# A change to a kernel

A Trainium2 kernel in Tile for eight cores. Each change is traced through the code before it is run; then its result is given, and at the end why.

## The inputs

From the reference program:

~~~python
kernel_name = 'mk_conv_preact_d2_conv_nchw8_9cf242'
_drawn_inputs = setup_float32
def setup_float32(seed: int = 0):
    np.random.seed(seed)
    _w = jnp.asarray
    def _rec_inputs():
        import jax
        import jax.numpy as jnp
        _gk = jax.random.key(0)
        x = -0.0001546 + 1 * jax.random.normal(jax.random.fold_in(_gk, 1), (8, 8, 1024, 1024), jnp.float32)
        return x
    x = _rec_inputs()
    def _L0_conv_setup():
        import jax, jax.numpy as jnp
        import numpy as np
        key = jax.random.key(0)
        k1, k2, k3 = jax.random.split(key, 3)
        x = jax.random.normal(k1, (16, 8, 1024, 1024), dtype=jnp.float32)
        weight = jax.random.normal(k2, (8, 8, 3, 3), dtype=jnp.float32) * 0.1
        bias = jax.random.normal(k3, (8,), dtype=jnp.float32) * 0.1
        return {'x': x, 'weight': weight, 'bias': bias}
    _L0_conv_all = _L0_conv_setup()
    _L0_conv_in = {k: v for k, v in _L0_conv_all.items() if k in ('weight', 'bias', )}
    del _L0_conv_all
    def _L1_conv_setup():
        import jax, jax.numpy as jnp
        import numpy as np
        import math
        B, C_IN, C_OUT = (32, 8, 8)
        H, W = (1024, 1024)
        KH, KW = (3, 3)
        STRIDE = 1
        PAD = 1
        key = jax.random.key(0)
        k1, k2, k3 = jax.random.split(key, 3)
        stdv = math.sqrt(1.0 / (C_IN * KH * KW))
        x = jax.random.normal(k1, (B, C_IN, H, W), dtype=jnp.float32)
        weight = jax.random.uniform(k2, (C_OUT, C_IN, KH, KW), dtype=jnp.float32, minval=-stdv, maxval=stdv)
        bias = jax.random.uniform(k3, (C_OUT,), dtype=jnp.float32, minval=-stdv, maxval=stdv)
        return {'input': x, 'weight': weight, 'bias': bias}
    _L1_conv_all = _L1_conv_setup()
    _L1_conv_in = {k: v for k, v in _L1_conv_all.items() if k in ('weight', 'bias', )}
    del _L1_conv_all
    return {
        "x": x,
        "L0_conv_weight": _L0_conv_in["weight"],
        "L0_conv_bias": _L0_conv_in["bias"],
        "L1_conv_weight": _L1_conv_in["weight"],
        "L1_conv_bias": _L1_conv_in["bias"],
    }
def setup_float32(seed=0):
    import zlib
    import numpy as np
    out = dict(_drawn_inputs(seed))
    spreads = {}
    factors = {}
    for name, (base, spread) in spreads.items():
        noise = np.random.default_rng([zlib.crc32(name.encode()), seed]).standard_normal(out[name].shape)
        drawn = base * np.exp(spread * noise) if base else spread * noise
        out[name] = jnp.asarray(drawn.astype(out[name].dtype))
    for name, factor in factors.items():
        out[name] = (out[name] * factor).astype(out[name].dtype)
    return out
def setup_inputs():
    return {k: jnp.asarray(v).astype(jnp.bfloat16) for k, v in setup_float32(0).items()}
~~~

## The kernel

This version passes the check below.

~~~python
import numpy as np
from concourse import mybir, bass
from concourse.libnrt import PhysicalAddress, get_dma_mask_from_physical, logical_to_physical_core_id
FP32 = mybir.dt.float32
BF16 = mybir.dt.bfloat16
ALU = mybir.AluOpType
ACTF = mybir.ActivationFunctionType
ENG = mybir.EngineType
NIMG, C, H, W = 8, 8, 1024, 1024
NBLK, RB = 11, 14
PITCH = W + 2
MAIN = RB * C
NARM = 512
EPS = 1e-5
SPACING = 145
TOP = {r: (SPACING * (r - 1) + 1) // 2 * 2 for r in range(1, 8)}
CUT = [0, 152, 294, 438, 584, 732, 878, 1024]
OWN = {r: (CUT[r - 1], CUT[r]) for r in range(1, 8)}
DEPTH = 7
SEQ = NIMG * NBLK
ACT_BLKS = (1, 3, 5, 7, 9)
DVE_BLKS = (0, 2, 4, 6, 8, 10)
ORDER = [1, 0] + list(range(2, NBLK))
FIRST = [1, 0, NBLK - 1] + list(range(2, NBLK - 1))
SPLIT = 7
NPC = 36
def input_shard_spec():
    return {}
def own_parts(rank, blk):
    lo, hi = OWN[rank]
    r0 = TOP[rank] + blk * RB
    a, b = max(lo, r0), min(hi, r0 + RB)
    return a, b, (a - r0) * C, (b - r0) * C
def store_order(i):
    order = []
    ranks = (1, 4, 5, 2, 3, 6, 7)
    if i == 0:
        free = {r: 0.0 for r in "LBA"}
        for k, b in enumerate(ORDER):
            for link, group in (("L", (1,)), ("B", (4, 5)), ("A", (2, 3, 6, 7))):
                size = sum(own_parts(r, b)[3] - own_parts(r, b)[2] for r in group) * 2.0 * PITCH
                free[link] = max(free[link], 1600.0 * k) + size / (434.0 if link == "L" else 216.0)
                order += [(free[link], ranks.index(r), r, k) for r in group]
    else:
        for r in ranks:
            rows = [own_parts(r, b)[1] - own_parts(r, b)[0] for b in ORDER]
            order += [(sum(rows[:k + 1]) / sum(rows), ranks.index(r), r, k) for k in range(NBLK)]
    return [(r, k) for _, _, r, k in sorted(order)]
def shared_consts():
    k = np.arange(128)
    row = np.where(k < 112, k // 8, np.where(k < 120, -1, 14))
    ch = k % 8
    rowmask = np.zeros((128, 3, RB), np.float32)
    for dy in range(3):
        for r in range(RB):
            rowmask[:, dy, r] = row == r + dy - 1
    ident = np.zeros((128, MAIN), np.float32)
    for m in range(MAIN):
        ident[m, m] = 1.0
    gsel = np.zeros((128, 128), np.float32)
    for g in range(4):
        gsel[g, :] = ch // 2 == g
    rep = np.zeros((128, 128), np.float32)
    for c in range(8):
        rep[c, :] = ch == c
    wide = np.concatenate([a.reshape(128, -1) for a in (rowmask, ident)], axis=1)
    return wide, np.concatenate([rep[0:8], gsel[0:8]], axis=1)
def core_consts():
    n = 2.0 * H * W
    pc = np.zeros((8, 128, NPC), np.float32)
    pc[:, :, 24:26] = 1.0
    for rank in TOP:
        for p in range(MAIN):
            g = (p % C) // 2
            own = [float(own_parts(rank, b)[2] <= p < own_parts(rank, b)[3]) for b in (0, NBLK - 1)]
            for seg, wt in enumerate((own[0], own[1], 3.0, NBLK - 5.0, len(DVE_BLKS) - 2.0, sum(own) + NBLK - 2.0)):
                pc[rank, p, seg * 4 + g] = wt * W / n
            pc[rank, p, 28 + g] = 1.0 / n
            pc[rank, p, 32 + g] = W / n
        if TOP[rank] == 0:
            pc[rank, 112:120, 24] = 0.0
        if TOP[rank] + NBLK * RB == H:
            pc[rank, 120:128, 25] = 0.0
    pc[:, :, 26:28] = 1.0 - pc[:, :, 24:26]
    return pc
def root_of(arm):
    rank = arm.logical % 8
    root = PhysicalAddress.from_phys(
        logical_to_physical_core_id(arm.logical - rank, arm.node_id_4, trn_type="TRN2"), node_id=arm.node_id_4)
    return rank, root
def kernel(tc, ins, outs):
    nc = tc.nc
    x, out = ins["x"], outs[0]
    pid = nc.partition_id()
    k = (pid + 6) % 7
    top = (k * SPACING + 1) // 2 * 2
    wide, few = shared_consts()
    wide_d = nc.inline_tensor(wide, name="wide_consts")
    few_d = nc.inline_tensor(few, name="few_consts")
    pc_d = nc.inline_tensor(core_consts(), name="core_consts")
    with tc.sbuf_pool(name="const", bufs=1) as cp, tc.sbuf_pool(name="img", bufs=1) as xp, \
            tc.sbuf_pool(name="landp", bufs=1) as lp:
        land = lp.tile([MAIN, 7, DEPTH, PITCH], BF16, name="land")
        T = [[cp.tile([4, 8, 2], FP32, name=f"T{w}_{i}") for i in range(NIMG)] for w in range(2)]
        XT = [xp.tile([128, NBLK, PITCH], BF16, name=f"X{j}") for j in range(4)]
        X = [XT[i % 4] for i in range(NIMG)]
        cst = cp.tile([128, wide.shape[1]], FP32, name="cst")
        fews = cp.tile([8, 256], FP32, name="fews")
        pcs = cp.tile([128, NPC], FP32, name="pcs")
        wt = [cp.tile([8, 73], BF16, name=f"wt{l}") for l in range(2)]
        zero = cp.tile([4, 2], FP32, name="zero")
        rowmask = cst[:, 0:42].rearrange("p (d r) -> p d r", d=3)
        ident = cst[:, 42:42 + MAIN]
        rep = fews[:, 0:128]
        gsel = fews[0:4, 128:256]
        G = pcs[0:MAIN, 0:24].rearrange("p (s g) -> p s g", s=6)
        def load(i):
            t = X[i]
            def block(b):
                nc.sync.dma_start(out=t[0:MAIN, b, 1:1 + W],
                                  in_=x[i, :, bass.ds(top + b * RB, RB), :].rearrange("c r w -> r c w"))
            for b in range(NBLK):
                block(b)
            nc.sync.dma_start(out=t[112:120, 0, 1:1 + W], in_=x[i, :, bass.ds((top + H - 1) % H, 1), :].rearrange("c r w -> c (r w)"))
            nc.sync.dma_start(out=t[112:120, 1:NBLK, 1:1 + W],
                              in_=x[i, :, bass.ds(top + RB - 1, 10 * RB), :].rearrange("c (b r) w -> c b r w", r=RB)[:, :, 0, :])
            nc.sync.dma_start(out=t[120:128, 0:NBLK - 1, 1:1 + W],
                              in_=x[i, :, bass.ds(top + RB, 10 * RB), :].rearrange("c (b r) w -> c b r w", r=RB)[:, :, 0, :])
            nc.sync.dma_start(out=t[120:128, NBLK - 1, 1:1 + W], in_=x[i, :, bass.ds((top + NBLK * RB) % H, 1), :].rearrange("c r w -> c (r w)"))
        nc.scalar.dma_start(out=fews[:], in_=few_d[:, :])
        nc.scalar.dma_start(out=cst[:], in_=wide_d[:, :])
        nc.gpsimd.dma_start(out=pcs[:], in_=pc_d[bass.ds(pid, 1), :, :].rearrange("o p f -> (o p) f"))
        for l in range(2):
            nc.gpsimd.dma_start(out=wt[l][:, 0:72].rearrange("i (o k) -> i o k", k=9), in_=ins[f"L{l}_conv_weight"].rearrange("o i h w -> i o (h w)"))
            nc.gpsimd.dma_start(out=wt[l][:, 72:73], in_=ins[f"L{l}_conv_bias"].rearrange("(c o) -> c o", o=1))
        load(0)
        nc.vector.memset(zero[:], 0.0)
        probe = cp.tile([4, 8, 2], FP32, name="probe")
        shared = [land[:], probe[:]] + [T[w][i][:] for w in range(2) for i in range(NIMG)]
        with tc.collective(replica_groups=[list(range(8))], shared_outs=shared, sems=3 * NIMG + 8 * DEPTH + 1) as cc:
            cc.wait_entry_barrier(synchronizes=shared)
            arr = cc.sems[2 * NIMG:2 * NIMG + 7 * DEPTH]
            cred = cc.sems[2 * NIMG + 7 * DEPTH:2 * NIMG + 8 * DEPTH]
            gone = cc.sems[2 * NIMG + 8 * DEPTH + 1:]
            def xchg(w, i, sl):
                return cc.remote_dma_broadcast_einops(T[w][i][:], sl[:], remote_sem=cc.sems[w * NIMG + i], repeat="R p f -> S p R f")
            def opening():
                inc = cc.remote_dma_broadcast_einops(probe[:], zero[:], remote_sem=cc.sems[2 * NIMG + 8 * DEPTH], repeat="R p f -> S p R f")
                cc.wait_inc(cc.sems[2 * NIMG + 8 * DEPTH], inc, acquire=[probe[:]])
            with tc.If(pid == 0) as cmp:
                opening()
                sink(tc, nc, cc, out, land, arr, cred, xchg, T, zero)
            with cmp.Else():
                with tc.sbuf_pool(name="small", bufs=3) as sp, tc.sbuf_pool(name="wconst", bufs=1) as wp, \
                        tc.psum_pool(name="pconv", bufs=3) as pp, tc.psum_pool(name="psm", bufs=2) as ps:
                    opening()
                    with tc.manual_schedule(engines={ENG.PE, ENG.DVE, ENG.Activation, ENG.Pool}):
                        worker(tc, nc, cc, locals())
def sink(tc, nc, cc, out, land, arr, cred, xchg, T, zero):
    for i in range(NIMG):
        for w in range(2):
            inc = xchg(w, i, zero)
            cc.wait_inc(cc.sems[w * NIMG + i], inc, acquire=[T[w][i][:]])
    for arm in tc.SwitchCoreId([ENG.Pool, ENG.SP, ENG.Activation], n=NARM):
        rank, root = root_of(arm)
        if rank:
            continue
        n = 0
        for i in range(NIMG):
            for r, k in store_order(i):
                b = ORDER[k]
                q = i * NBLK + k
                s = q % DEPTH
                phys = logical_to_physical_core_id(arm.logical + r, arm.node_id_4, trn_type="TRN2")
                m_in = get_dma_mask_from_physical(phys, root.phys)
                a0, a1, p0, p1 = own_parts(r, b)
                slot = land[p0:p1, r - 1, s, :]
                cc.wait_inc(arr[s * 7 + r - 1], bin(m_in).count("1"), acquire=[slot])
                eng = nc.sync if n % 2 == 0 else nc.scalar
                n += 1
                eng.dma_start(out=out[i, :, a0:a1, :].rearrange("c r w -> r c w"), in_=slot[:, 1:1 + W])
                if q + DEPTH < SEQ:
                    m_out = get_dma_mask_from_physical(root.phys, phys)
                    dst = PhysicalAddress.from_phys(phys, node_id=arm.node_id_4)
                    cc.remote_sem_update(cred[s], pid=dst.pnc, routing_id=dst.rid, dma_engine_mask=m_out & -m_out, release=[slot])
def worker(tc, nc, cc, env):
    cp, sp, wp, pp, ps = env["cp"], env["sp"], env["wp"], env["pp"], env["ps"]
    X, T, wt, pcs, land, G = (env[n] for n in ("X", "T", "wt", "pcs", "land", "G"))
    rowmask, gsel, rep, ident = (env[n] for n in ("rowmask", "gsel", "rep", "ident"))
    arr, cred, gone, load = env["arr"], env["cred"], env["gone"], env["load"]
    AX = mybir.AxisListType.X
    repb = wp.tile([8, 128], BF16, name="repb")
    junk = wp.tile([MAIN, W], BF16, name="junk")
    blank = wp.tile([128, 512], BF16, name="blank")
    one = wp.tile([128, 1], FP32, name="one")
    gb16 = wp.tile([MAIN, 4], BF16, name="gb16")
    sums = [wp.tile([4, 2], FP32, name=f"sums{j}") for j in range(2)]
    base, base_sum, bias_col, wexps = [], [], [], []
    ND, NA, NP = 2 * len(DVE_BLKS), len(ACT_BLKS), 2 * len(ACT_BLKS)
    def xchg(w, i, sl):
        inc = env["xchg"](w, i, sl)
        cc.wait_inc(cc.sems[w * NIMG + i], inc, acquire=[T[w][i][:]])
    def warm(n):
        d = ps.tile([128, 512], FP32, name="warm", tag="sm")
        for _ in range(n):
            nc.tensor.matmul(d[:], lhsT=blank[:, 0:128], rhs=blank[:], start=True, stop=True)
    def expand(l):
        wexp = ps.tile([128, 73], FP32, name="wexp", tag="sm")
        nc.tensor.matmul(wexp[:], lhsT=repb[:], rhs=wt[l][:], start=True, stop=True)
        we = wp.tile([128, 73], FP32, name=f"we{l}")
        nc.scalar.copy(out=we[:], in_=wexp[:])
        wexps.append(we)
    def build(l):
        w9 = wexps[l][:, 0:72].rearrange("p (o k) -> p o k", k=9)
        b_ = wp.tile([128, 3, RB, C], FP32, name=f"base{l}")
        tmp = wp.tile([128, 2, 3, RB, C], FP32, name="basetmp")
        bs = wp.tile([128, MAIN], FP32, name=f"bsum{l}")
        bf = b_[:].rearrange("p d r c -> p d (r c)")
        base.append(b_[:].rearrange("p d r c -> p (d r c)"))
        base_sum.append(bs)
        bias_col.append(wexps[l][0:MAIN, 72:73])
        def term(dy, dst):
            wv = w9[:, :, dy * 3:dy * 3 + 3].rearrange("p o d -> p d o")
            wv = wv.unsqueeze(2).to_broadcast([128, 3, RB, C])
            mv = rowmask[:, dy, :].unsqueeze(1).unsqueeze(3).to_broadcast([128, 3, RB, C])
            nc.gpsimd.tensor_tensor(out=dst, in0=wv, in1=mv, op=ALU.mult)
        def add(dst, a, b):
            nc.gpsimd.tensor_tensor(out=dst, in0=a, in1=b, op=ALU.add)
        yield term(0, b_[:])
        yield term(1, tmp[:, 0])
        yield term(2, tmp[:, 1])
        yield add(b_[:], b_[:], tmp[:, 0])
        yield add(b_[:], b_[:], tmp[:, 1])
        yield add(bs[:], bf[:, 0, :], bf[:, 1, :])
        yield add(bs[:], bs[:], bf[:, 2, :])
    def aggregate(A, s, bn, lo, hi):
        nc.vector.bn_aggr(out=A[:, s, 0:2], in_=bn[:, lo:hi, :].rearrange("p a b -> p (a b)"))
    def square(A, s):
        nc.vector.tensor_tensor(out=A[:, s, 2:3], in0=A[:, s, 0:1], in1=A[:, s, 0:1], op=ALU.mult)
    def accumulate(A, s):
        nc.vector.tensor_tensor(out=A[:, s, 1:2], in0=A[:, s, 1:2], in1=A[:, s, 2:3], op=ALU.add)
    class Stats1:
        def __init__(self, i):
            self.i = i
            self.bn = sp.tile([MAIN, 2 * len(DVE_BLKS), 6], FP32, name="bn1")
            self.A = sp.tile([MAIN, 3, 3], FP32, name="A1")
            self.B = sp.tile([MAIN, len(ACT_BLKS)], FP32, name="B1")
            self.total = sums[i % 2]
        def act(self, lo, hi):
            for j in range(lo, hi):
                nc.scalar.activation(out=junk[:], in_=X[self.i][0:MAIN, ACT_BLKS[j], 1:1 + W], func=ACTF.Square, scale=1.0 / 32.0,
                                     accum_out=self.B[:, j:j + 1])
        def pe(self, lo, hi):
            if lo == 0:
                self.acc = pp.tile([MAIN, W], FP32, name="acc")
            for j in range(lo, hi):
                nc.tensor.matmul(self.acc[0:4, 0:512], lhsT=gb16[:], rhs=X[self.i][0:MAIN, ACT_BLKS[j // 2], 1 + 512 * (j % 2):513 + 512 * (j % 2)],
                                 start=j == 0, stop=j == NP - 1)
        def reduce(self):
            nc.scalar.activation(out=junk[0:4, 0:512], in_=self.acc[0:4, 0:512], func=ACTF.Identity, accum_out=self.total[:, 0:1])
        def dve(self, lo, hi):
            last = 2 * len(DVE_BLKS) - 2
            for j in range(lo, hi):
                h = j % 2
                nc.vector.bn_stats(out=self.bn[:, j, :], in_=X[self.i][0:MAIN, DVE_BLKS[j // 2], 1 + 512 * h:513 + 512 * h])
                if j == last:
                    aggregate(self.A, 0, self.bn, 0, 2)
                    aggregate(self.A, 1, self.bn, 2, last)
            if hi == last + 2:
                square(self.A, slice(0, 2))
                aggregate(self.A, 2, self.bn, last, last + 2)
                accumulate(self.A, slice(0, 2))
        def finish(self):
            A, B = self.A, self.B
            square(A, slice(2, 3))
            pst = ps.tile([4, 2], FP32, name="pst1", tag="sm")
            mm = nc.tensor.matmul
            mm(pst[:], lhsT=ident[0:4, 0:4], rhs=self.total[:], start=True, stop=False)
            for j in range(len(ACT_BLKS)):
                mm(pst[:, 1:2], lhsT=pcs[0:MAIN, 32:36], rhs=B[:, j:j + 1], start=False, stop=False)
            mm(pst[:], lhsT=G[:, 0, :], rhs=A[:, 0, 0:2], start=False, stop=False)
            mm(pst[:], lhsT=G[:, 4, :], rhs=A[:, 1, 0:2], start=False, stop=False)
            mm(pst[:], lhsT=G[:, 1, :], rhs=A[:, 2, 0:2], start=False, stop=False)
            mm(pst[:, 1:2], lhsT=G[:, 1, :], rhs=A[:, 2, 2:3], start=False, stop=True)
            sl = sp.tile([4, 2], FP32, name="sl")
            nc.vector.tensor_copy(sl[:], pst[:])
            return sl
    class Norm:
        def __init__(self, w, i):
            self.w = w
            t = X[i]
            pb = ps.tile([128, 16], FP32, name="pb", tag="sm")
            nc.tensor.matmul(pb[:], lhsT=gsel, rhs=T[w][i][:].rearrange("p r s -> p (r s)"), start=True, stop=True)
            st = sp.tile([128, 2], FP32, name="st")
            nc.vector.tensor_reduce(out=st[:], in_=pb[:].rearrange("p (r s) -> p s r", s=2), axis=AX, op=ALU.add)
            mean = st[:, 0:1]
            v = sp.tile([128, 5], FP32, name="v")
            nc.vector.tensor_scalar(out=v[:, 1:2], in0=st[:, 1:2], scalar1=EPS, scalar2=None, op0=ALU.add)
            nc.vector.scalar_tensor_tensor(out=v[:, 0:1], in0=mean, scalar=mean, in1=st[:, 1:2], op0=ALU.mult, op1=ALU.min)
            std, rstd = v[:, 2:3], v[:, 3:4]
            nc.scalar.activation(out=std, in_=v[:, 0:1], func=ACTF.Sqrt, bias=v[:, 1:2], scale=-1.0)
            ad = sp.tile([128, 2], FP32, name="ad")
            nc.vector.tensor_scalar(out=ad[:], in0=pcs[:, 26:28], scalar1=mean, scalar2=None, op0=ALU.mult)
            nc.vector.reciprocal(out=rstd, in_=std)
            def pads(lo, hi):
                nc.vector.tensor_copy(t[:, lo:hi, 0:PITCH:PITCH - 1], mean.unsqueeze(2).to_broadcast([128, hi - lo, 2]))
            def edge(e):
                rows = t[96:128, e * (NBLK - 1), 1:1 + W]
                nc.vector.tensor_scalar(out=rows, in0=rows, scalar1=pcs[96:128, 24 + e:25 + e], scalar2=ad[96:128, e:e + 1],
                                        op0=ALU.mult, op1=ALU.add)
            pads(0, SPLIT - 2)
            self.wsc = sp.tile([128, 3, MAIN], BF16, name="wsc")
            b3 = base[w].rearrange("p (a b) -> p a b", a=3)
            nc.vector.tensor_scalar(out=self.wsc[:, 0, :], in0=b3[:, 0, :], scalar1=rstd, scalar2=None, op0=ALU.mult)
            nc.vector.scalar_tensor_tensor(out=self.wsc[:, 1, :], in0=b3[:, 1, :], scalar=rstd, in1=ident, op0=ALU.mult, op1=ALU.add)
            nc.vector.tensor_tensor(out=v[:, 4:5], in0=mean, in1=rstd, op=ALU.mult)
            nc.vector.tensor_scalar(out=self.wsc[:, 2, :], in0=b3[:, 2, :], scalar1=rstd, scalar2=None, op0=ALU.mult)
            self.mr = v[:, 4:5]
            self.bias = None
            edge(0)
            pads(SPLIT - 2, NBLK)
            self.late = lambda: edge(1)
        def finish(self):
            pbias = ps.tile([MAIN, 1], FP32, name="pbias", tag="sm")
            nc.tensor.matmul(pbias[:], lhsT=base_sum[self.w][:], rhs=self.mr, start=True, stop=True)
            self.b2 = sp.tile([MAIN, 2], FP32, name="bias")
            self.bias = self.b2[:, 0:1]
            nc.vector.tensor_tensor(out=self.bias, in0=bias_col[self.w], in1=pbias[:], op=ALU.subtract)
            self.late()
    def conv(i, b, nm, bn=None, split=0):
        t = X[i]
        acc = pp.tile([MAIN, W], FP32, name="acc")
        part = [acc[:, 0:512], acc[:, 512:W]]
        if split:
            tail = ps.tile([MAIN, 512], FP32, name="tail", tag="sm")
            part[1] = tail[:]
        def mms(h):
            for d in range(3):
                nc.tensor.matmul(part[h], lhsT=nm.wsc[:, d, :], rhs=t[:, b, 512 * h + d:512 * h + d + 512],
                                 start=d == 0, stop=d == 2)
        def stat(h):
            if bn is not None:
                nc.vector.bn_stats(out=bn[:, 2 * b + h, :], in_=part[h])
        def evac(lo, hi, src):
            nc.scalar.activation(out=t[0:MAIN, b, 1 + lo:1 + hi], in_=src, func=ACTF.Identity, bias=nm.bias, scale=1.0)
        mms(0)
        if nm.bias is None:
            nm.finish()
        if split:
            stat(0)
            mms(1)
            stat(1)
            evac(0, 512, part[0])
            evac(512, W, part[1])
        else:
            mms(1)
            stat(0)
            stat(1)
            evac(0, W, acc[:])
    def conv1(i, nm, extra, fill):
        bn = sp.tile([MAIN, 2 * NBLK, 6], FP32, name="bn2")
        A = sp.tile([MAIN, 4, 3], FP32, name="A2")
        gb = sp.tile([MAIN, 16], FP32, name="gb")
        last = NBLK - 1
        for k, b in enumerate(FIRST):
            conv(i, b, nm, bn, int(k == last))
            for step in extra.get(k, ()):
                step()
            if k == 1:
                nc.vector.tensor_scalar(out=gb[:], in0=pcs[0:MAIN, 0:16], scalar1=nm.bias, scalar2=2.0, op0=ALU.mult, op1=ALU.mult)
                nc.vector.tensor_tensor(out=nm.b2[:, 1:2], in0=nm.bias, in1=nm.bias, op=ALU.mult)
            if k == 3:
                aggregate(A, 0, bn, 0, 2)
            if k == 4:
                aggregate(A, 2, bn, 2 * last, 2 * last + 2)
            if k == last - 3:
                aggregate(A, 1, bn, 2, 2 * last - 6)
                halo(i, 0)
            if k == last - 2:
                square(A, slice(0, 3))
                accumulate(A, slice(0, 3))
        fill()
        aggregate(A, 3, bn, 2 * last - 6, 2 * last)
        square(A, slice(3, 4))
        pst = ps.tile([4, 2], FP32, name="pst2", tag="sm")
        mm = nc.tensor.matmul
        mm(pst[:], lhsT=G[:, 5, :], rhs=nm.b2[:], start=True, stop=False)
        for s, g in ((0, 0), (1, 3), (2, 1), (3, 2)):
            mm(pst[:, 1:2], lhsT=gb[:, 4 * g:4 * g + 4], rhs=A[:, s, 0:1], start=False, stop=False)
            mm(pst[:], lhsT=G[:, g, :], rhs=A[:, s, 0:2], start=False, stop=False)
        mm(pst[:, 1:2], lhsT=G[:, 2, :], rhs=A[:, 3, 2:3], start=False, stop=True)
        sl = sp.tile([4, 2], FP32, name="sl")
        nc.vector.tensor_copy(sl[:], pst[:])
        return sl
    def halo(i, part):
        t = X[i]
        top, bot = ((1, SPLIT - 1), (0, SPLIT - 2)) if part == 0 else ((SPLIT - 1, NBLK), (SPLIT - 2, NBLK - 1))
        nc.sync.dma_start(out=t[112:120, top[0]:top[1], 1:1 + W], in_=t[104:112, top[0] - 1:top[1] - 1, 1:1 + W])
        nc.sync.dma_start(out=t[120:128, bot[0]:bot[1], 1:1 + W], in_=t[0:8, bot[0] + 1:bot[1] + 1, 1:1 + W])
    def send(i, places):
        for arm in tc.SwitchCoreId([ENG.Pool], n=NARM):
            rank, root = root_of(arm)
            if not rank:
                continue
            mask = get_dma_mask_from_physical(arm.pa.phys, root.phys)
            lanes = bin(mask).count("1")
            for k in places:
                if k == 0 and i:
                    cc.wait_inc(gone[i - 1], lanes * NBLK, acquire_for_writing=[X[i - 1][:]], block_collective=True)
                if k == NBLK:
                    cc.wait_inc(gone[i], lanes * NBLK, block_collective=True)
                    continue
                b = ORDER[k]
                q = i * NBLK + k
                s = q % DEPTH
                if q >= DEPTH:
                    cc.wait_inc(cred[s], 1, block_collective=True)
                _, _, p0, p1 = own_parts(rank, b)
                cc.remote_dma(land[p0:p1, rank - 1, s, :], X[i][p0:p1, b, :], remote_sem=arr[s * 7 + rank - 1], local_sem=gone[i],
                              pid=root.pnc, routing_id=root.rid, dma_engine_mask=mask)
    nc.vector.memset(one[:], 1.0)
    nc.scalar.activation(out=one[:], in_=one[:], func=ACTF.Sqrt)
    nc.vector.memset(blank[:], 0.0)
    for j in range(2):
        nc.vector.memset(sums[j][:], 0.0)
    nc.vector.tensor_copy(repb[:], rep)
    s1 = Stats1(0)
    s1.dve(0, 3)
    s1.act(0, 2)
    warm(12)
    expand(0)
    expand(1)
    for _ in build(0):
        pass
    nc.vector.tensor_copy(gb16[:], pcs[0:MAIN, 28:32])
    s1.dve(3, ND)
    s1.act(2, NA)
    s1.pe(0, 6)
    warm(2)
    s1.pe(6, 8)
    warm(2)
    s1.pe(8, NP)
    s1.reduce()
    warm(3)
    xchg(0, 0, s1.finish())
    load(1)
    load(2)
    for _ in build(1):
        pass
    warm(4)
    n1 = Norm(0, 0)
    warm(4)
    s1 = Stats1(1)
    extra = {2: [lambda: s1.dve(0, 1)], 3: [lambda: s1.act(0, 1)], 4: [lambda: s1.dve(1, 2)], 6: [lambda: s1.act(1, 2)]}
    sl2 = conv1(0, n1, extra, lambda: s1.pe(0, 4))
    halo(0, 1)
    xchg(1, 0, sl2)
    load(3)
    for i in range(NIMG):
        nxt, ahead = i + 1 < NIMG, i + 2 < NIMG
        if i == 0:
            s1.act(2, 3)
            s1.dve(2, 4)
            s1.pe(4, NP)
            s1.reduce()
        elif ahead:
            s1.pe(4, NP)
        else:
            warm(4)
        n2 = Norm(1, i)
        warm(4)
        if i == 0:
            for k in range(0, 2):
                conv(i, ORDER[k], n2)
            send(i, range(0, 2))
            s1.dve(4, ND)
            s1.act(3, 4)
            conv(i, ORDER[2], n2)
            s1.act(4, NA)
            for k in range(3, 5):
                conv(i, ORDER[k], n2)
            xchg(0, 1, s1.finish())
            s1 = Stats1(2)
            s1.dve(0, ND)
            for k in range(5, NBLK):
                conv(i, ORDER[k], n2)
                if k in (5, 6, 8):
                    s1.act((5, 6, 8).index(k), (5, 6, 8).index(k) + 1)
                if k == 8:
                    n1 = Norm(0, 1)
            send(i, range(2, NBLK))
        else:
            for k in range(NBLK):
                conv(i, ORDER[k], n2)
                if i == 1 and k == 0:
                    s1.reduce()
                    xchg(0, 2, s1.finish())
                    s1 = Stats1(3)
                if ahead and i > 1 and k == 1:
                    s1.reduce()
                if ahead and k:
                    s1.dve(*((k - 1, k) if k < NBLK - 1 else (k - 1, ND)))
                    if 2 <= k < 2 + NA:
                        s1.act(k - 2, k - 1)
                if nxt and k == 7:
                    n1 = Norm(0, i + 1)
            if i == 1:
                s1.pe(0, NP)
                s1.reduce()
            send(i, range(0, NBLK))
            if i + 3 < NIMG:
                load(i + 3)
        if nxt:
            extra = {2: [lambda: s1.act(3, 4)], 5: [lambda: s1.act(4, 5)]} if i == 0 else {}
            later = Stats1(i + 3) if i and i + 3 < NIMG else None
            filler = s1 if i == 0 else later
            sl2 = conv1(i + 1, n1, extra, (lambda: filler.pe(0, 4)) if filler else (lambda: warm(4)))
            halo(i + 1, 1)
            xchg(1, i + 1, sl2)
            if i:
                if ahead:
                    xchg(0, i + 2, s1.finish())
                s1 = later
    send(NIMG - 1, [NBLK])
~~~

## The check

Each version is built for the chip and then run in the instruction-level simulator with its race detector on. The run must end, and the outputs must be finite and agree with the reference within bounds. A version can fail by a data race, a semaphore race, a deadlock, NaN or inf, wrong values, a read of memory that it has not written, or a refusal by the build. The simulator fills memory that was never written with NaN and refuses most reads of bytes that still belong to an earlier tile. Tile gives a tile its slot at its first write; tiles of one tag take their slots in the order in which the code first writes them, while other ready work may be reordered; a deadlock over slots is found when the kernel is built. The race detector takes semaphore waits and drains, with what follows from them, as order. Queue order serves between TensorE's matmuls and transposes, except in the row-tile case below; on another engine it does not order a compute instruction's write after an earlier compute instruction's read, whatever the distance. It also counts as data races, when nothing orders them, two engines on one PSUM bank and 32-partition quadrant, reads included; two matmuls from different row tiles of one tiling mode into one bank and quadrant; and two Pool instructions in which different Q7 cores both read or both write the same 16 partitions, the cores being counted from each operand's start partition. A wait on an engine's compute instruction covers its earlier compute instructions. Most reads of SBUF or PSUM bytes last written under another tensor's name are refused, padding included.

## Change 1, to the kernel above

~~~diff
--- before.py
+++ after.py
@@ -16,7 +16,7 @@
 TOP = {r: (SPACING * (r - 1) + 1) // 2 * 2 for r in range(1, 8)}
 CUT = [0, 152, 294, 438, 584, 732, 878, 1024]
 OWN = {r: (CUT[r - 1], CUT[r]) for r in range(1, 8)}
-DEPTH = 7
+DEPTH = 5
 SEQ = NIMG * NBLK
 ACT_BLKS = (1, 3, 5, 7, 9)
 DVE_BLKS = (0, 2, 4, 6, 8, 10)
@@ -137,16 +137,17 @@
         nc.vector.memset(zero[:], 0.0)
         probe = cp.tile([4, 8, 2], FP32, name="probe")
         shared = [land[:], probe[:]] + [T[w][i][:] for w in range(2) for i in range(NIMG)]
-        with tc.collective(replica_groups=[list(range(8))], shared_outs=shared, sems=3 * NIMG + 8 * DEPTH + 1) as cc:
+        with tc.collective(replica_groups=[list(range(8))], shared_outs=shared, sems=2 * NIMG + 8 * DEPTH + 5) as cc:
             cc.wait_entry_barrier(synchronizes=shared)
             arr = cc.sems[2 * NIMG:2 * NIMG + 7 * DEPTH]
             cred = cc.sems[2 * NIMG + 7 * DEPTH:2 * NIMG + 8 * DEPTH]
-            gone = cc.sems[2 * NIMG + 8 * DEPTH + 1:]
+            gone = cc.sems[2 * NIMG + 8 * DEPTH:2 * NIMG + 8 * DEPTH + 4]
+            ready = cc.sems[2 * NIMG + 8 * DEPTH + 4]
             def xchg(w, i, sl):
                 return cc.remote_dma_broadcast_einops(T[w][i][:], sl[:], remote_sem=cc.sems[w * NIMG + i], repeat="R p f -> S p R f")
             def opening():
-                inc = cc.remote_dma_broadcast_einops(probe[:], zero[:], remote_sem=cc.sems[2 * NIMG + 8 * DEPTH], repeat="R p f -> S p R f")
-                cc.wait_inc(cc.sems[2 * NIMG + 8 * DEPTH], inc, acquire=[probe[:]])
+                inc = cc.remote_dma_broadcast_einops(probe[:], zero[:], remote_sem=ready, repeat="R p f -> S p R f")
+                cc.wait_inc(ready, inc, acquire=[probe[:]])
             with tc.If(pid == 0) as cmp:
                 opening()
                 sink(tc, nc, cc, out, land, arr, cred, xchg, T, zero)
@@ -406,9 +407,9 @@
             lanes = bin(mask).count("1")
             for k in places:
                 if k == 0 and i:
-                    cc.wait_inc(gone[i - 1], lanes * NBLK, acquire_for_writing=[X[i - 1][:]], block_collective=True)
+                    cc.wait_inc(gone[(i - 1) % 4], lanes * NBLK, acquire_for_writing=[X[i - 1][:]], block_collective=True)
                 if k == NBLK:
-                    cc.wait_inc(gone[i], lanes * NBLK, block_collective=True)
+                    cc.wait_inc(gone[i % 4], lanes * NBLK, block_collective=True)
                     continue
                 b = ORDER[k]
                 q = i * NBLK + k
@@ -416,7 +417,7 @@
                 if q >= DEPTH:
                     cc.wait_inc(cred[s], 1, block_collective=True)
                 _, _, p0, p1 = own_parts(rank, b)
-                cc.remote_dma(land[p0:p1, rank - 1, s, :], X[i][p0:p1, b, :], remote_sem=arr[s * 7 + rank - 1], local_sem=gone[i],
+                cc.remote_dma(land[p0:p1, rank - 1, s, :], X[i][p0:p1, b, :], remote_sem=arr[s * 7 + rank - 1], local_sem=gone[i % 4],
                               pid=root.pnc, routing_id=root.rid, dma_engine_mask=mask)
     nc.vector.memset(one[:], 1.0)
     nc.scalar.activation(out=one[:], in_=one[:], func=ACTF.Sqrt)
@@ -474,15 +475,13 @@
                 conv(i, ORDER[k], n2)
             send(i, range(0, 2))
             s1.dve(4, ND)
-            s1.act(3, 4)
-            conv(i, ORDER[2], n2)
-            s1.act(4, NA)
-            for k in range(3, 5):
+            s1.act(3, NA)
+            for k in range(2, 4):
                 conv(i, ORDER[k], n2)
             xchg(0, 1, s1.finish())
             s1 = Stats1(2)
             s1.dve(0, ND)
-            for k in range(5, NBLK):
+            for k in range(4, NBLK):
                 conv(i, ORDER[k], n2)
                 if k in (5, 6, 8):
                     s1.act((5, 6, 8).index(k), (5, 6, 8).index(k) + 1)
@@ -499,7 +498,8 @@
                 if ahead and i > 1 and k == 1:
                     s1.reduce()
                 if ahead and k:
-                    s1.dve(*((k - 1, k) if k < NBLK - 1 else (k - 1, ND)))
+                    if 2 * k <= ND:
+                        s1.dve(2 * k - 2, 2 * k)
                     if 2 <= k < 2 + NA:
                         s1.act(k - 2, k - 1)
                 if nxt and k == 7:
~~~

### Trace

1. The diff, hunk by hunk.
   - `DEPTH = 5`: the `land` shape, the slot `s = q % DEPTH`, and the sizes of `arr` and `cred`.
   - Semaphores: the count becomes `2 * NIMG + 8 * DEPTH + 5`, `gone` shrinks from 8 to 4, and `ready` is a new name for the opening semaphore.
   - `opening`: uses `ready` in place of an index.
   - `send`: `gone[(i - 1) % 4]` and `gone[i % 4]` in the two waits and in `local_sem`.
   - Image 0 of the second convolution: `s1.act(3, NA)` in one go, `xchg(0, 1, ...)` after block k=3 instead of k=4, and the remaining loop from 4.
   - Later images: `s1.dve` takes two half-blocks per step for k = 1..6.

2. Semaphore layout. The count is 16 + 40 + 5 = 61, indices 0..60. The exchanges use `w * NIMG + i`, 0..15. `arr` is 16..50, 35 entries, and its largest index is 4*7+6 = 34. `cred` is 51..55, `gone` is 56..59 and `ready` is 60. In the old layout `gone` started after the opening semaphore; now it starts at the first free index and `ready` comes last. The question is whether `ready` aliases an entry of `gone`. The slice ends at offset 4 and `ready` is offset 4, so it does not. `root_of` and `sink` take `arr` and `cred` as arguments and touch no other index. The worker takes `gone` from `locals()`, where it still exists.

3. Space. `land` per partition is 7 * 5 * 1026 * 2 = 71,820 bytes against 100,548 before. Nothing else grows, so SBUF use falls.

4. Credits at DEPTH 5. SEQ is 88. The worker waits `cred[s]` once for each q from 5 to 87, 83 waits. The sink sends one when `q + DEPTH < SEQ`, that is q = 0..82, 83 updates. The update for q and the wait for q+5 share s. The first trip: q=5 waits `cred[0]`, raised after the store of q=0. A middle trip: q=44 waits `cred[4]`, raised by q=39. The last: q=87 has s=2 and is met by q=82, s=2. A second update of `cred[s]` can only follow the arrival of the slot that the first one admitted, so at most one is outstanding. The counts close.

5. Arrival semaphores. The sink waits `arr[s * 7 + r - 1]` by the bit count of the mask, and the sender passes that mask as `dma_engine_mask`. Reuse of an `arr` entry by q+5 is gated by `cred[s]`, sent with `release=[slot]` after the wait on q and the store. An overwrite of a slot under the reading store is excluded by that release.

6. Does the sink's fixed order deadlock with two fewer slots? For one rank `store_order` keeps k ascending: for image 0 `free[link]` never falls with k, and later images use a cumulative share, ties being sorted by k. So when the sink waits for (r, k), all earlier k of r have been stored and credited, and r is not held by credit. It could be held by an exchange needing another rank that is held by credit. In image 0 the Norm of image 1, at k==8, needs `xchg(0, 1, ...)` from all ranks. That is written between `send(i, range(0, 2))` and `send(i, range(2, NBLK))`, so only q=0 and 1 precede it on Pool, and neither waits for credit.

7. Later images. Sends of image i follow `xchg(1, i, ...)`, itself written after the sends of image i-1. Those sends need credits up to q = 11(i-1)+10-5 = 11i-6, which is in image i-1 and so earlier in the sink's order. For i=1 that is q=5, for i=7 it is q=71. The first sends of image i wait for the last five slots of image i-1, also earlier in the order. No cycle appears.

8. Reuse of `gone`. Image 0 increments `gone[0]` by lanes*11 in its two `send` calls. The wait for it is at k == 0 of `send(1, ...)`. Image 4 increments `gone[0]` from `send(4, ...)`, on Pool after `send(1)`, `send(2)` and `send(3)`. So the old 11 transfers are all consumed before any new increment is issued, on the same engine, behind a `block_collective=True` wait. Image 3 uses `gone[3]`, waited at the start of `send(4)`; image 7 reuses it and `send(NIMG - 1, [NBLK])` waits `gone[3]`. Image 6 uses `gone[2]`, waited at the start of `send(7)`; image 2 was waited in `send(3)`.

9. Does a second wait on one `gone` entry count from zero? `cred[s]` is waited with 1 repeatedly across separate `send` calls, each with its own arms, and `arr` entries repeatedly in the sink. `wait_inc` is therefore relative to what was consumed, and `lanes * NBLK` is the same for both uses in one rank's arm. Different ranks have different lane counts, but each core runs only its own arm, on its own semaphores. How the builder keeps that count across arms is not printed; the repeated `cred` waits rest on the same mechanism.

10. Image buffers. X is indexed by i % 4, as is `gone` now. `load(i + 3)` overwrites X[(i-1) % 4] after `acquire_for_writing=[X[i - 1][:]]` in `send(i)`. For i=1, `load(4)` overwrites X[0], acquired on `gone[0]`. For i=4, `load(7)` overwrites X[3], acquired on `gone[3]`. The Trainium skill's DMA page says only the full completion count shows that a transfer is done; the wait takes all 11 transfers by all lanes, and no other transfer can fill that count by step 8.

11. Image 0 statistics. For image 1, `act` ran (0,1) and (1,2) in conv1(0) and (2,3) at the top; now (3,5) completes the five columns of B. `dve` ran 0..2 in conv1(0), 2..4 at the top, then (4, 12). `pe` ran 0..10 and `reduce` followed. So every operand of `finish` is written before its matmuls. Convolution takes k=0,1, then 2,3, then 4..10: all eleven once. `s1.act` for image 2 still runs at k = 5, 6, 8, and `Norm(0, 1)` at 8 follows the exchange.

12. Does moving `s1.finish()` ahead of block 4 starve PSUM? `pst1` uses tag "sm" with two slots; its predecessors `pb` and `pbias` are read by DVE earlier. `acc` tiles for k=2,3 are emptied by ACT in order. ACT meets the two squares before those evacuations and they need only X[1], which is loaded. There is no cycle. `junk` is written by ACT alone, as before.

13. Paired `dve` steps. ND is 12. k=1 gives (0,2), k=2 (2,4), k=3 (4,6), and k=6 (10,12); k=7 fails `2 * k <= ND`. At j=10 the aggregates over 0:2 and 2:10 read columns already written. At hi=12, `square`, the third aggregate over 10:12 and `accumulate` run once. The old last step (9, 12) had the same end. For i=1, `s1` becomes `Stats1(3)` at k=0 before the first `dve`.

14. Could DVE now wait earlier on something it feeds? At iteration i it reads image i+2, whose load was issued in iteration i-1 after the `gone` wait for image i-2. That depends on credits for image i-2, not on DVE work of iteration i. The first read at k=1 depended on the same load before. `Norm(0, i + 1)` at k=7 follows in DVE order and does not touch `bn1` or `A1`, so the tag order of those tiles is unchanged.

15. Weighing. No certain fault was found. The riskiest access is the overwrite of X[i - 1] by `load(i + 3)` under a reused `gone` entry; it is closed by `cc.wait_inc(gone[(i - 1) % 4], lanes * NBLK, acquire_for_writing=[X[i - 1][:]], block_collective=True)`, which consumes all increments three images before the entry is used again. The remaining doubt is the builder's handling of a local semaphore waited twice. The forecast is a pass.

Verdict before the run: it passes the check (chance of passing: 88 in 100).

### Result

The version passed the check.

## Why change 1 passed

A near version failed with a semaphore race:

~~~text
concourse.bass_interp.WorkerRaceCondition: Worker process crashed during simulation: 2 (exit code 1), 3 (exit code 1), 6 (exit code 1), 7 (exit code 1)
Worker 2 raised bass_rust.SemaphoreRace: Pool (I-117762) waits for semaphore $152 collective_51_88 >= 1, which can be met by core 0 (I-203) (incremented it to 1) and also by core 0 (I-215) (incremented it to 3): on hardware the wait may pass after either.
(The other workers' errors are in this exception's `raised`, and on stderr.)
~~~

From that version to this one (the hunks that bear on the fault; one other is left out):

~~~diff
--- before.py
+++ after.py
@@ -138,8 +138,10 @@
         probe = cp.tile([4, 8, 2], FP32, name="probe")
         shared = [land[:], probe[:]] + [T[w][i][:] for w in range(2) for i in range(NIMG)]
-        with tc.collective(replica_groups=[list(range(8))], shared_outs=shared, sems=2 * NIMG + 7 * DEPTH + 3) as cc:
+        with tc.collective(replica_groups=[list(range(8))], shared_outs=shared, sems=2 * NIMG + 8 * DEPTH + 5) as cc:
             cc.wait_entry_barrier(synchronizes=shared)
             arr = cc.sems[2 * NIMG:2 * NIMG + 7 * DEPTH]
-            cred, gone, ready = cc.sems[2 * NIMG + 7 * DEPTH:]
+            cred = cc.sems[2 * NIMG + 7 * DEPTH:2 * NIMG + 8 * DEPTH]
+            gone = cc.sems[2 * NIMG + 8 * DEPTH:2 * NIMG + 8 * DEPTH + 4]
+            ready = cc.sems[2 * NIMG + 8 * DEPTH + 4]
             def xchg(w, i, sl):
                 return cc.remote_dma_broadcast_einops(T[w][i][:], sl[:], remote_sem=cc.sems[w * NIMG + i], repeat="R p f -> S p R f")
@@ -182,5 +184,5 @@
                     m_out = get_dma_mask_from_physical(root.phys, phys)
                     dst = PhysicalAddress.from_phys(phys, node_id=arm.node_id_4)
-                    cc.remote_sem_update(cred, pid=dst.pnc, routing_id=dst.rid, dma_engine_mask=m_out & -m_out, release=[slot])
+                    cc.remote_sem_update(cred[s], pid=dst.pnc, routing_id=dst.rid, dma_engine_mask=m_out & -m_out, release=[slot])
 def worker(tc, nc, cc, env):
     cp, sp, wp, pp, ps = env["cp"], env["sp"], env["wp"], env["pp"], env["ps"]
@@ -414,7 +416,7 @@
                 s = q % DEPTH
                 if q >= DEPTH:
-                    cc.wait_inc(cred, 1, block_collective=True)
+                    cc.wait_inc(cred[s], 1, block_collective=True)
                 _, _, p0, p1 = own_parts(rank, b)
-                cc.remote_dma(land[p0:p1, rank - 1, s, :], X[i][p0:p1, b, :], remote_sem=arr[s * 7 + rank - 1], local_sem=gone,
+                cc.remote_dma(land[p0:p1, rank - 1, s, :], X[i][p0:p1, b, :], remote_sem=arr[s * 7 + rank - 1], local_sem=gone[i % 4],
                               pid=root.pnc, routing_id=root.rid, dma_engine_mask=mask)
     nc.vector.memset(one[:], 1.0)
~~~

The easiest place to break was flow control over the `land` slots. Every q from 5 to 87 waits for a credit before its `remote_dma` overwrites slot `q % DEPTH`. Here the wait is `cc.wait_inc(cred[s], 1, block_collective=True)`, and core 0 answers with `cc.remote_sem_update(cred[s], ..., release=[slot])`.

A second update of `cred[s]` needs block q+5 to arrive in that slot, and its sender issues it only after the wait that takes the first update. So one wait on `cred[s]` can meet only one increment. The q=0 credit admits q=5, whose arrival precedes the next update of `cred[0]`.

The near version had one `cred` for all slots. Five blocks can be in flight before any credit is taken, so core 0 can release several slots with nothing ordering the later updates after the first wait or after the update that it counts. The message says so: the Pool wait for `>= 1` can be met by core 0's increment to 1 and also by the one to 3. The name `collective_51_88` likely carries index 51, which is 16 + 35, the place of the single `cred` in the near version. The deciding rule, that one wait must not be meetable by different increments with no order between them, comes from the message.

The four `gone` entries are also safe: each image's count is waited for on Pool before the next image's transfers.

On a chip. No chip run of this version is shown, and a pass in the simulator leaves that open.

The trace in hindsight. The forecast was right. Step 4 decided it: "at most one is outstanding" is exactly what the shared `cred` lacked. Step 15 instead named the `X[i - 1]` overwrite as riskiest.

Step 2 is false in "`root_of` and `sink` take `arr` and `cred` as arguments and touch no other index": `root_of` takes only `arm`, and `sink` also waits on `cc.sems[w * NIMG + i]`, indices 0 to 15; neither touches `gone` or `ready`, so the layout still holds.

Step 12 is false in "its predecessors `pb` and `pbias`": `warm(4)` follows `Norm(1, 0)`, so the two "sm" tiles before `pst1` are `warm` and `pbias`.

Step 14 is false for i=1 in "whose load was issued in iteration i-1 after the `gone` wait for image i-2": `load(3)` is issued before the loop, with no such wait; it holds for i=2 to 5.

Step 9 rested on unprinted builder behaviour; the pass settles for the simulator that reused `gone` and `cred` entries are counted properly.

To carry over. When a ring of slots is flow-controlled by credits from another core, check for each credit semaphore that its next increment is ordered after the wait for the previous one, or after the increment which that wait counts; one semaphore per slot gave that here, one shared by all slots did not.
